# A change to a kernel

A Trainium2 kernel in raw Bass. Each change is traced through the code before it is run; then its result is given, and at the end why.

## The inputs

From the reference program:

~~~python
kernel_name = 'mk_gnn_resnorm_d4_gnn_r16_01fff4'
~~~

The reference program's inputs, by name, type and shape:

~~~text
x: float32 [6250, 128]
src: int32 [100000]
dst: int32 [100000]
edge_attr_3: float32 [100000, 3]
edge_weight: float32 [100000]
L0_gnn_W_att_w: float32 [128, 128]
L0_gnn_W_att_b: float32 [128]
L0_gnn_W1_w: float32 [128, 128]
L0_gnn_W1_b: float32 [128]
L0_gnn_W2_w: float32 [128, 128]
L0_gnn_W2_b: float32 [128]
L0_gnn_a: float32 [256, 1]
L1_gnn_Wq: float32 [128, 128]
L1_gnn_Wk: float32 [128, 128]
L1_gnn_Wv: float32 [128, 128]
L1_gnn_We: float32 [3, 4]
L1_gnn_Wo: float32 [128, 128]
L1_gnn_bo: float32 [128]
L1_gnn_Wm: float32 [256, 128]
L1_gnn_bm: float32 [128]
L2_gnn_We1: float32 [256, 64]
L2_gnn_be1: float32 [64]
L2_gnn_We2: float32 [64, 64]
L2_gnn_be2: float32 [64]
L2_gnn_Wn1: float32 [192, 128]
L2_gnn_bn1: float32 [128]
L2_gnn_Wn2: float32 [128, 128]
L2_gnn_bn2: float32 [128]
L3_gnn_W1: float32 [128, 128]
L3_gnn_b1: float32 [128]
L3_gnn_W2: float32 [128, 128]
L3_gnn_b2: float32 [128]
~~~

## The kernel

This version passes the check below. Parts that the changes do not touch are left out, as marked.

~~~python
import concourse.bass as bass
from concourse import mybir
from contextlib import ExitStack
F32 = mybir.dt.float32
BF16 = mybir.dt.bfloat16
I32 = mybir.dt.int32
U32 = mybir.dt.uint32
ALU = mybir.AluOpType
ACT = mybir.ActivationFunctionType
AX = mybir.AxisListType
P = 128
D = 128
N, E = 6250, 100000
ET = -(-E // P)
BT = 4
NT = -(-N // (P * BT)) * BT
NB = NT // BT
NP = NT * P
G = 4
RING = 4
USED = -(-N // P)
STEPS = -(-(ET + USED - 1) // (G * RING)) * G * RING
GROUPS = STEPS // G
ITERS = GROUPS // RING
SB = -(-STEPS // P)
COLS = SB * P
CG = 8
CRING = 12
CSLOTS = CG * CRING
# ... lines 30 to 34 left out
SPAN = RUN + 1
LONE = ET // SPAN
LONE_SLOTS = 12
SP_ROWS, ROW_REGS = 64, 16
RTILE_GROUPS = -(-(ET - LONE) // CG)
LONE_EVERY = RUN // CG
# ... lines 41 to 48 left out
def place_lag(k):
    t = CG * k + CG - USED
    return CRING - 1 - k + (dense(t) // CG if t >= 0 else -1)
# ... lines 52 to 57 stand in the diff
EH = 64
PAD_DST = 1 << 20
SORT = 8 * P
# ... lines 61 to 67 left out
class Chain:
    def __init__(self, eng, sem, base=0):
        self.eng, self.sem, self.base, self.n = eng, sem, base, 0
# ... lines 71 to 73 left out
    def wait(self):
        self.eng.wait_ge(self.sem, self.base + self.n)
def edge_rounds(eng, body):
    for g in range(RING):
        body(0, g, g, RING)
    with eng.Fori(1, ITERS - 1) as i:
        for g in range(RING):
            body(i, g, RING, RING)
    for g in range(RING):
        body(ITERS - 1, g, RING, RING - 1 - g)
def later(i, g, by):
    return i + (g + by) // RING, (g + by) % RING
def build(nc, x, edge_i, edge_f, W_att_w, W_att_b, W1_w, W1_b, W2_w, W2_b, a_vec,
# ... lines 87 to 89 left out
    with ctx:
        def sb(name, shape, dt=F32):
            return ctx.enter_context(nc.sbuf_tensor(name, shape, dt))
        early, early_sems = ExitStack(), []
        def sem(name, early_only=True):
            if early_only and early_sems is not None:
                early_sems.append(early.enter_context(nc.semaphore(name)))
                return early_sems[-1]
            return ctx.enter_context(nc.semaphore(name))
        def dram(name, shape):
            return nc.dram_tensor(name, shape, F32, kind="Internal").ap()
        t0 = dram("table_attention", [NP, 2 * D])
        t1 = dram("table_key_value", [NP, 2 * D])
# ... lines 103 to 107 left out
        step2_slot_dram = nc.dram_tensor("step2_slot_dram", [COLS], I32, kind="Internal").ap()
        step2_node_dram = nc.dram_tensor("step2_node_dram", [COLS], I32, kind="Internal").ap()
        step_need_dram = nc.dram_tensor("step_need_dram", [COLS], I32, kind="Internal").ap()
        step2_need_dram = nc.dram_tensor("step2_need_dram", [COLS], I32, kind="Internal").ap()
# ... lines 112 to 125 stand in the diff
        step_rows = arena[:, STEP_RING:STEP_RING + RING * G * AW].rearrange("p (s c) -> p s c", c=AW)
        assert STEP_RING - ONCE * AW >= NT * D + STEPS
        conv_ring = arena[:, 0:(CSLOTS + LONE_SLOTS) * D]
        LOOK2 = NT * 3 * EH // 2
        look2 = arena[:, 0:LOOK2].bitcast(BF16).rearrange("p (t c) -> p t c", t=NT)
        mlp_ring = arena[:, LOOK2:LOOK2 + CSLOTS * EH]
        rel_rows = arena[:, LOOK2 + CSLOTS * EH:LOOK2 + CSLOTS * EH + 2 * CG * P].bitcast(BF16).rearrange("p (k e) -> p k e", k=2)
        src_t = sb("src_t", [P, COLS], I32)
# ... lines 134 to 140 stand in the diff
        step_node = sb("step_node", [1, COLS], I32)
        idx_now = sb("idx_now", [P, CSLOTS], I32)
# ... lines 143 to 151 stand in the diff
        junk = sb("junk", [P, 2, G * D])
        put_i = sb("put_i", [P, RING, G], I32)
        iota_i = sb("iota_i", [P, P], I32)
        iota = sb("iota", [P, P])
# ... lines 156 to 208 left out
        kv_row = ew[0:1, 0:ET]
        last_i = key[0:1, 0:ET].bitcast(I32)
        tabf = tab[:, :, :].rearrange("p t c -> p (t c)")
        got_f = tabf[:, 0:SB * 4 * P].rearrange("p (b c) -> p b c", b=SB)
        lookf = look[:, :, :].rearrange("p t c -> p (t c)")
        got_if = arena[:, NT * D:NT * D + SB * 2 * P].rearrange("p (b c) -> p b c", b=SB)
        got_i = tabf[:, SB * 4 * P:SB * 6 * P].bitcast(I32).rearrange("p (b c) -> p b c", b=SB)
        bias = tabf[:, 0:COLS * H].rearrange("p (h s) -> p s h", h=H)
# ... lines 217 to 222 left out
        at = [0]
        def tab_rows(words, rows=P):
# ... lines 225 to 236 left out
        bank = [pair[n // 2][:, (n % 2) * 512:(n % 2 + 1) * 512] for n in range(8)]
# ... lines 238 to 248 left out
        zeros2 = wide[0:1, :, :, :].rearrange("p a b c -> p (a b c)")[:, P + 2 * CG * EH:2 * P + 3 * CG * EH].bitcast(BF16)[:, 0:512]
        hot8 = hotf[:, :, :, :].rearrange("p a b c -> p (a b c)").rearrange("p (k u e) -> p k u e", k=2, u=CG)
        step_slot = hot[:, :, :, :].rearrange("p a b c -> p (a b c)").bitcast(I32)[0:1, 0:STEPS]
        step_offset = hotT[:, :, :].rearrange("p a b -> p (a b)").bitcast(I32)[0:1, 0:STEPS]
        zeros = wide[0:1, 0, :, :].rearrange("p u c -> p (u c)").bitcast(BF16)[:, 0:512]
# ... lines 254 to 264 stand in the diff
        rounds = sem("gather_rounds", False)
        gathered = [sem(f"gathered{g}", False) for g in range(RING)]
# ... lines 267 to 273 stand in the diff
        X_FROM = [0, 2, 5, 9, NB]
# ... lines 275 to 283 stand in the diff
        rows_cleared, loaded_tiles, slots_done, tiles_ready, tiles_T = (
            sem("rows_cleared"), sem("loaded_tiles"), sem("slots_done"), sem("tiles_ready"), sem("tiles_T"))
# ... lines 286 to 294 left out
        l0_landed, l0_copied, tables_in, walk_made = (sem(f"l0_{n}") for n in ("landed", "copied", "tables_in", "walk_made"))
        tile_in = [sem(f"l0_tile_in{n}", False) for n in range(G)]
        FETCHED = 4
        assert STEP_RING - ONCE * AW + ONCE_FROM * AW >= NT * D + SB * 2 * P and FETCHED * G <= ONCE - ONCE_FROM
        def tile_landed(pool, j):
            pool.wait_ge(tile_in[j % G], 16 * G * (j // G + 1))
            pool.sem_inc(l0_landed, 1)
        def tile_group(pool, j):
            for u in range(G):
# ... lines 304 to 307 left out
                q_.indirect_dma_start(once_f[:, at:at + D + 2], None, t0, bass.IndirectOffsetOnAxis(
                    ap=src_t[:, t:t + 1].bitcast(U32), axis=0)).then_inc(tile_in[j % G], 16)
# ... lines 310 to 314 left out
        with nc.Block() as block:
            @block.sync
            def _(sp):
                with nc.allow_non_contiguous_dma(reason="last dst of each tile, step tables"):
                    sp.dma_start(last_i[:, :], edge_i[:, 2 * P - 1:2 * P].rearrange("t one -> one t")).then_inc(loaded_dst, 16)
# ... lines 320 to 325 left out
                    for b in range(NB):
                        if b == 3:
# ... lines 328 to 330 left out
                            sp.dma_start(step_tile_dram.rearrange("(b p) -> p b", p=P), walk_i[:, :]).then_inc(node_out, 16)
# ... lines 332 to 334 left out
                sp.dma_start(step_node[:, :], step_node_dram.rearrange("(one s) -> one s", one=1)).then_inc(node_in, 16)
                sp.wait_ge(rel1_made, 1)
                sp.dma_start(rel1_dram.rearrange("(b p e) -> p b e", p=P, b=SB), rel1_b).then_inc(rel1_out, 16)
                sp.wait_ge(node_in, 16)
            @block.gpsimd
# ... lines 340 to 346 stand in the diff
                    last = q_.memset(tT0[n][:, :, AW:2 * D], 0.0)
                last.then_inc(t0_padded, 1)
                pool.wait_ge(iota_made, 5)
                q_.affine_select(out=pick_last[:, :], in_=pick_last[:, :], compare_op=ALU.not_equal, fill=1.0,
                                 base=1 - P, pattern=[[0, P]], channel_multiplier=1).then_inc(pick_made, 1)
                q_.affine_select(out=ident[:, :], in_=ident[:, :], compare_op=ALU.not_equal, fill=1.0,
                                 base=0, pattern=[[-1, P]], channel_multiplier=1).then_inc(const_made, 1)
                pool.wait_ge(keys_done, 1)
                for b in range(SB):
                    at = bass.IndirectOffsetOnAxis(ap=put_i[:, :, :].rearrange("p a b -> p (a b)")[:, b:b + 1].bitcast(U32), axis=0)
                    q_.indirect_dma_start(got_i[:, b, :], None, edge_i, at).then_inc(steps_got, 16)
                    q_.indirect_dma_start(got_f[:, b, :], None, edge_f, at).then_inc(steps_got, 16)
# ... lines 359 to 361 left out
                pool.wait_ge(keys_made, 1)
# ... lines 363 to 366 left out
            def _(dve):
# ... lines 368 to 381 left out
                ch(v.memset(we2[0:EH, EH:P], 0.0))
                ch(v.memset(we2[EH:P, 0:EH], 0.0))
                dve.wait_ge(iota_made, 3)
                ch(v.tensor_copy(iota[:, :], iota_i[:, :]))
                ch(v.tensor_copy(part[:, :], part_i[:, :]))
# ... lines 387 to 393 stand in the diff
                ch(v.tensor_copy(junk[0:1, :, :].rearrange("p a b -> p (a b)")[:, 0:ET], last_i[:, :]))
                ch(v.tensor_copy(iota_b[:, :], iota[:, :]))
                ch.wait()
                v.tensor_add(kv_row[:, :], kv_row[:, :], junk[0:1, :, :].rearrange("p a b -> p (a b)")[:, 0:ET]).then_inc(tile_row_done, 1)
# ... lines 398 to 461 left out
                def step_slots():
                    slot = small[:, 2, SB:2 * SB]
# ... lines 464 to 498 left out
                for b in range(3, NB):
# ... lines 500 to 502 left out
                    elif b < 9:
                        next(keys_by_part)
                    else:
                        next(slots_by_part)
                assert next(keys_by_part, None) is None and next(slots_by_part, None) is None
# ... lines 508 to 521 stand in the diff
                dve.wait_ge(rel_kept, 2)
                dve.wait_ge(rel1_made, 1)
                steps_rel = rel[:, 0:STEPS]
# ... lines 525 to 531 left out
            def _(pe):
# ... lines 533 to 540 left out
                t_.matmul(bank[1][:, 0:ET - 512], ones[0:1, :], kv_row[:, 512:ET], start=True, stop=True).then_inc(keys_T, 1)
# ... lines 542 to 566 left out
                def turn_edges(n, rows, turned):
                    for b in range(SB):
                        last = t_.transpose(edge_plane(n, b), rows(b), ident[:, :])
                    last.then_inc(turned, 1)
                pe.wait_ge(w0_made, 6)
                turn(0)
                for b in range(NB):
                    project(b)
                    if b + 1 < NB:
                        turn(b + 1)
# ... lines 577 to 588 stand in the diff
                pe.wait_ge(ew_kept, 2)
                turn_edges(0, lambda b: got_f[:, b, 2 * P:3 * P], attr_T)
                pe.wait_ge(attr_kept, 2)
                turn_edges(1, lambda b: got_f[:, b, 3 * P:4 * P], attr_T)
            @block.scalar
            def _(act):
                def first(dst, src):
                    act.dma_start(dst, src).then_inc(loaded_first, 16)
                def turned(b):
# ... lines 598 to 600 left out
                    s_.copy(rT[:, b % 2, :], bank[4][:, :]).then_inc(xT_kept, 1)
# ... lines 602 to 608 left out
                for n in range(4):
                    start, end = X_FROM[n] * BT, X_FROM[n + 1] * BT
                    act.dma_start(xs[:, start:end, :], x.rearrange("(t p) d -> p t d", p=P)[:, start:end, :]).then_inc(loaded_x[n], 16)
# ... lines 612 to 616 left out
                s_.copy(b0[:, D + 1:D + 2], bank[5][:, 2:3]).then_inc(w0_made, 1)
                s_.copy(wad[:, 1:2], bank[5][:, 3:4]).then_inc(w0_made, 1)
                s_.copy(w2T[:, :], bank[4][:, D:2 * D]).then_inc(w0_made, 1)
                turned(0)
                act.wait_ge(w0_made, 6)
                for b in range(NB):
# ... lines 623 to 625 left out
                    s_.activation(dst_score[:, b * BT * P:(b + 1) * BT * P], bank[7][:, :], ACT.Identity, bias=wad[:, 1:2]).then_inc(score_kept, 1)
                act.wait_ge(rows_ready, 1)
                s_.copy(rel1_b, got_if[:, :, P:2 * P]).then_inc(rel1_made, 1)
                act.wait_ge(ew_T, 1)
                s_.copy(ew[:, 0:512], bank[0]).then_inc(ew_kept, 1)
                s_.copy(ew[:, 512:COLS], bank[1][:, 0:COLS - 512]).then_inc(ew_kept, 1)
                for n in range(3):
                    act.wait_ge(attr_T, n + 1)
                    c = bank[2 * (n + 1) % 4], bank[2 * (n + 1) % 4 + 1]
                    s_.copy(attr[n][:, 0:512], c[0]).then_inc(attr_kept, 1)
                    s_.copy(attr[n][:, 512:STEPS], c[1][:, 0:STEPS - 512]).then_inc(attr_kept, 1)
                act.wait_ge(rel_kept, 2)
                act.wait_ge(ew_kept, 2)
                for k in range(RING):
                    place_edges(k, k)
        def tiles(b):
# ... lines 642 to 664 stand in the diff
            eng.reg_load(regs[g % len(regs)], step_node[0:1, bass.ds(k * G, G)])
        def nodes_of(eng, regs, g):
            return [eng.snap(r, min_val=0, max_val=NT - 1) for r in regs[g % len(regs)]]
        def hots(g):
# ... lines 669 to 678 left out
        def norm_stats(ch, y, var):
            ch.eng.sem_inc(rounds, 1)
# ... lines 681 to 683 left out
            ch.eng.sem_inc(rounds, 1)
# ... lines 685 to 687 left out
        def factors(ch, b, std, factors_made):
            ch.eng.wait_ge(std, b + 1)
# ... lines 690 to 698 left out
        def root(act, b, var, std):
            act.wait_ge(var, b + 1)
            s_.activation(stat[:, :, 6], mv[:, :, 1], ACT.Sqrt, bias=eps[:, 0:1]).then_inc(std, 1)
        l0_logit, l0_wide, l0_sum, l0_v, l0_p, l0_bias = (
# ... lines 703 to 708 stand in the diff
        sort_got = sem("sort_got", False)
        sort_rows_out = sem("sort_rows_out")
        rel_out = junk[:, 1, :].bitcast(BF16)[:, 0:COLS]
# ... lines 712 to 718 left out
        with nc.Block() as block:
            @block.vector
            def _(dve):
                regs = node_regs(dve, "l0_node", RING)
                now_at = [0]
                def sorting():
                    ch = Chain(dve, sort_v)
                    now, then, other = key[:, :], sort_a, sort_b
# ... lines 727 to 750 left out
                    while k < SORT:
                        ch.wait()
                        first_merge(now, then, k, SORT)
                        now, then, other = then, (other if k == 2 else now), None
                        yield
                        d = k // 4
                        while d:
                            ch.wait()
                            merge(now, then, d)
                            now, then = then, now
# ... lines 761 to 768 left out
                    now, then = then, now
                    yield
                    d = half // 2
                    while d:
                        ch.wait()
                        merge(now, then, d)
                        now, then = then, now
# ... lines 776 to 779 left out
                    while k <= P:
                        turn()
                        now, then = then, now
# ... lines 783 to 786 left out
                        now, then = then, now
                        d = k // 4
                        while d:
# ... lines 790 to 792 left out
                            now, then = then, now
                            d //= 2
                        turn()
                        now, then = then, now
# ... lines 797 to 800 left out
                        now, then = then, now
                        d = half // 2
                        while d:
# ... lines 804 to 806 left out
                            now, then = then, now
# ... lines 808 to 810 left out
                    now, then = then, now
# ... lines 812 to 814 left out
                    columns = now.bitcast(I32)
# ... lines 816 to 835 left out
                    counts, e, node, base = (tiny[:, n, :] for n in range(4))
# ... lines 837 to 854 left out
                    for m in (8 * CSLOTS, 4 * CSLOTS, 2 * CSLOTS, CSLOTS):
                        yield
                        ch(v.tensor_scalar(out=counts, in0=e, scalar1=float(m), scalar2=float(-m), op0=ALU.is_ge, op1=ALU.mult))
# ... lines 858 to 864 stand in the diff
                    ch.wait()
                    v.tensor_copy(slot_i[:, :], e).then_inc(sort_slots, 1)
                    numbered.append(now_at[0])
                    assert now_at[0] < LOOKED_UP
# ... lines 869 to 887 left out
                    dve.sem_inc(sort_rel, 1)
# ... lines 889 to 960 left out
            def _(pool):
                loaded = [pool.alloc_register(f"l0_free{n}") for n in range(ROW_REGS)]
                bounded = pool.alloc_register("l0_free_at")
                for j in range(FETCHED, TILE_GROUPS):
# ... lines 965 to 970 left out
                    if j >= ONCE_GROUPS:
                        n = j - ONCE_GROUPS
                        if n % ROW_REGS == 0:
                            end = min(n + ROW_REGS, FREE_FROM)
                            pool.reg_load(loaded[0:end - n], free_at[:, n:end])
                        pool.reg_alu(bounded, loaded[n % ROW_REGS], 0, ALU.max)
                        pool.wait_ge(l0_copied, pool.snap(bounded, min_val=0, max_val=GROUPS - 1) + 1)
                        pool.sem_inc(rounds, 1)
# ... lines 979 to 981 left out
            def _(sp):
                regs = [sp.alloc_register(f"l0_tile{n}") for n in range(RING * G)]
                first, bounded, slot_reg = (sp.alloc_register(f"l0_{n}") for n in ("need", "need_bounded", "slot"))
                def copied(g, round_end):
                    sp.wait_ge(l0_rows[g], round_end)
                    sp.sem_inc(l0_copied, 1)
                def copies(m, steps, start):
                    sp.reg_load(regs, steps[0:1, bass.ds(m * RING * G - start, RING * G)])
                    for g in range(RING):
                        if not isinstance(m, int) or m:
                            sp.wait_ge(l0_wide, m * RING + g - RING + 1)
                        sp.reg_alu(first, regs[g * G + G - 1], 2, ALU.logical_shift_right)
                        sp.reg_alu(bounded, first, ONCE_FROM // G, ALU.max)
                        sp.wait_ge(l0_landed, sp.snap(bounded, min_val=ONCE_FROM // G, max_val=TILE_GROUPS + ONCE_FROM // G - 1) - (ONCE_FROM // G - 1))
                        sp.sem_inc(rounds, 1)
                        for u in range(G):
                            sp.reg_alu(slot_reg, regs[g * G + u], ONCE - 1, ALU.bitwise_and)
                            slot = sp.snap(slot_reg, min_val=0, max_val=ONCE - 1)
                            sp.dma_start(step_rows[:, g * G + u, 0:D + 2], once_f[:, bass.ds(slot * AW, D + 2)]).then_inc(l0_rows[g], 16)
                        if g:
# ... lines 1002 to 1007 stand in the diff
                    sp.wait_ge(slots_done, 1)
                    sp.dma_start(step_slot_dram.rearrange("(b p) -> p b", p=P), slot_i[:, :]).then_inc(slots_out, 16)
                    sp.dma_start(step_need_dram.rearrange("(b p) -> p b", p=P), need_i[:, :]).then_inc(slots_out, 16)
                sp.wait_ge(tables_in, 32)
                turn = EARLY_STEPS // (RING * G)
                copies(0, step_tile[0], 0)
                with sp.Fori(1, turn) as m:
                    copies(m, step_tile[0], 0)
# ... lines 1016 to 1022 stand in the diff
                def keep_turned(n, columns):
                    for h in range(2):
                        act.wait_ge(sort_T, 2 * n + h + 1)
                        s_.copy(columns[:, h * 512:(h + 1) * 512], bank[4 + h]).then_inc(sort_kept, 1)
# ... lines 1027 to 1142 left out
        with nc.Block() as block:
# ... lines 1144 to 1260 left out
            def _(act):
# ... lines 1262 to 1281 left out
                def keys_values(b):
# ... lines 1283 to 1286 left out
                    s_.copy(n1KV[b % 2][:, 2 * 2 * D:4 * 2 * D], bank[4][:, :]).then_inc(n1_kv_kept, 1)
# ... lines 1288 to 1303 left out
            def _(pool):
                pool.wait_ge(n1_hn, NB)
# ... lines 1306 to 1311 stand in the diff
                                 n1KV[b % 2].rearrange("p (t c) -> p t c", t=BT)).then_inc(t1_out[b % 2], 16)
                sp.wait_ge(t1_out[0], 16 * ((NB + 1) // 2))
                sp.wait_ge(t1_out[1], 16 * (NB // 2))
        (l1_placed, l1_away, l1_hot, l1_hotT, l1_q, l1_gm, l1_gmB, l1_neg, l1_p, l1_wide, l1_sum,
         l1_v) = (sem(f"l1_{n}") for n in (
# ... lines 1317 to 1321 left out
        with nc.Block() as block:
            @block.gpsimd
# ... lines 1324 to 1347 stand in the diff
                    if past:
                        act.wait_ge(l1_hot, k)
                    for u in range(G):
                        last = s_.activation(away[:, u * P:(u + 1) * P], iota[:, :], ACT.Abs, scale=-1.0,
                                             bias=rel_now[:, g * G + u:g * G + u + 1])
                    last.then_inc(l1_away, 1)
                def one_hot(i, g, past):
# ... lines 1355 to 1358 left out
                    s_.activation(flat(hotf[:, g, :, :]), away, ACT.Relu, scale=-1.0, bias=1.0).then_inc(l1_hot, 1)
                def weights(i, g):
                    act.wait_ge(l1_neg, i * RING + g + 1)
                    s_.activation(wide[:, g, :, D:AW], lg[:, g, 1, :].rearrange("p (u h) -> p u h", u=G), ACT.Exp,
                                  bias=small[:, g, 1:2])
                    s_.activation(small[:, g, 2:3], small[:, (g - 1) % RING, 1:2], ACT.Exp, scale=-1.0,
                                  bias=small[:, g, 1:2]).then_inc(l1_p, 1)
# ... lines 1366 to 1384 left out
            def _(pe):
                regs = node_regs(pe, "l1_q")
# ... lines 1387 to 1415 left out
            def _(dve):
                regs = node_regs(dve, "l1_node")
                L1 = 5
                def add(i, g, u, nodes):
# ... lines 1420 to 1425 left out
                    else:
                        dve.wait_ge(l1_sum, k + 1)
                        dve.wait_ge(l1_acc[G - 1], k + 2)
                        v.tensor_copy(neg_max[:, bass.ds(nodes[0], G)], small[:, g, 1:2].to_broadcast([P, G]))
                        v.scalar_tensor_tensor(out=here, in0=here, scalar=small[:, g, 2:3], in1=new,
                                               op0=ALU.mult, op1=ALU.add).then_inc(l1_acc[0], 1)
# ... lines 1432 to 1438 stand in the diff
                    v.tensor_scalar(out=hotT_f[:, g, :], in0=rel1_rows[:, g // 2, g % 2 * G * P:(g % 2 + 1) * G * P], scalar1=part[:, 0:1],
                                    scalar2=None, op0=ALU.is_equal).then_inc(l1_hotT, 1)
                def back(i, g):
                    nodes = nodes_of(dve, regs, g)
                    return lambda u: add(i, g, u, nodes)
                def step(i, g, past, left):
# ... lines 1445 to 1460 stand in the diff
                                              op0=ALU.mult, op1=ALU.max))
                    ch.wait()
                    v.reduce_max(small[:, g, 0:1], lg[:, g, 1, :], axis=AX.X).then_inc(l1_gm, 1)
                    if past:
# ... lines 1465 to 1479 left out
                dve.sem_inc(l1_acc[G - 1], 2)
# ... lines 1481 to 1483 left out
                edge_rounds(dve, step)
                widen(ITERS - 1, RING - 1)
                for g in range(1, RING):
                    load_nodes(dve, regs, (ITERS - 1) * RING + g, g)
# ... lines 1488 to 1494 stand in the diff
                for used in early_sems[0::4]:
                    sp.sem_clear(used)
# ... lines 1497 to 1774 left out
            sem(f"l2_{n}") for n in ("placed", "hotT", "look", "pre", "silu1", "silu1T", "silu1T_kept", "e", "silu2", "hot_sum", "sum", "acc"))
        l2_rel_in = [sem(f"l2_rel_in{n}") for n in range(2)]
        LB, ST, EB = bank[0:2], bank[2], bank[4]
        with nc.Block() as block:
# ... lines 1779 to 1797 left out
                def rows(k, n):
                    sp.dma_start(rel_rows[:, n, :], rel2_dram[bass.ds(k * CG * P, 2 * CG * P)].partition_broadcast(P)).then_inc(l2_rel_in[n], 16)
# ... lines 1800 to 1896 left out
            def _(dve):
                first = [dve.alloc_register(f"l2_node{g}") for g in range(2)]
                slots = [dve.alloc_register(f"l2_slot{u}") for u in range(CG)]
                need = [dve.alloc_register(f"l2_need{n}") for n in range(2)]
# ... lines 1901 to 1905 left out
                def before_silu(i, g, k):
# ... lines 1907 to 1910 left out
                    for u in range(CG):
                        slot = dve.snap(slots[u], min_val=0, max_val=CSLOTS - 1)
# ... lines 1913 to 1955 left out
        CHUNKS = [(0, 5), (5, 10), (10, NB)]
# ... lines 1957 to 1961 left out
        assert sorted(b for kind, b in ORDER if kind == HIDDEN) == list(range(NB)) == sorted(b for kind, b in ORDER if kind == TABLE)
# ... lines 1963 to 1965 left out
        with nc.Block() as block:
            @block.sync
            def _(sp):
# ... lines 1969 to 1975 stand in the diff
                sp.dma_start(lone_src.rearrange("one (n e) -> one n e", e=P),
                             edge_i[0:LONE * SPAN, :].rearrange("(one n r) c -> one n r c", one=1, r=SPAN)[:, :, RUN, 0:P]).then_inc(n3_slots, 16)
# ... lines 1978 to 2021 left out
            def _(pe):
# ... lines 2023 to 2040 left out
                def second(b):
# ... lines 2042 to 2059 left out
            def _(act):
# ... lines 2061 to 2081 left out
                for kind, b in ORDER:
# ... lines 2083 to 2087 left out
                    elif kind == ROOT:
                        first, end = CHUNKS[b]
                        act.wait_ge(n3_stats, end)
                        s_.activation(rs[:, first * BT:end * BT, 2], rs[:, first * BT:end * BT, 1], ACT.Sqrt,
                                      bias=eps[:, 0:1]).then_inc(n3_std, 1)
# ... lines 2093 to 2102 left out
        def convolution(name, table, table_out, settled_dve, settled_act, settled_sp, settled_pe=None, also_act=None, also_dve=None):
# ... lines 2104 to 2106 left out
            placed, tiles_landed, hot_made, summed, added, cleared, sp_row_in, act_row_in, sp_tile_in, act_tile_in = (
                sem(f"{name}_{n}") for n in ("placed", "landed", "hot", "sum", "acc", "cleared", "sp_row_in", "act_row_in", "sp_tile_in", "act_tile_in"))
# ... lines 2109 to 2454 left out
~~~

## The check

Each version is built for the chip and then run in the instruction-level simulator with its race detector on. The run must end, and the outputs must be finite and agree with the reference within bounds. A version can fail by a data race, a semaphore race, a deadlock, NaN or inf, wrong values, a read of memory that it has not written, or a refusal by the build. The simulator fills memory that was never written with NaN and refuses most reads of bytes that still belong to an earlier tile.

## Change 1, to the kernel above

~~~diff
--- before.py
+++ after.py
@@ -52,6 +52,9 @@
 TILE_GROUPS = -(-ET // G)
 ONCE, ONCE_FROM = 32, 8
 ONCE_GROUPS = ONCE // G
+TILES = TILE_GROUPS * G
+KV_SLOTS = 16
+KV_GROUPS = KV_SLOTS // G
 LOOKUP_AT = 188
 AW = 132
 H, HD = 4, 32
@@ -112,14 +115,18 @@
         rel1_dram = nc.dram_tensor("rel1_dram", [COLS * P], BF16, kind="Internal").ap()
         step_slot_dram = nc.dram_tensor("step_slot_dram", [COLS], I32, kind="Internal").ap()
         step_tile_dram = nc.dram_tensor("step_tile_dram", [COLS], I32, kind="Internal").ap()
+        free_dram = nc.dram_tensor("free_dram", [TILE_GROUPS], I32, kind="Internal").ap()
         step_node_dram = nc.dram_tensor("step_node_dram", [COLS], I32, kind="Internal").ap()
         xs = sb("x_nodes", [P, NT, D])
         acc_all = sb("acc", [P, NT + CG - BT, AW])
         acc = acc_all[:, 0:NT, :]
         tab = sb("tab", [P, NT, AW])
-        arena = sb("arena", [P, NT * 3 * D // 2 + RING * G * 2 * D])
+        ARENA = NT * 3 * D // 2 + RING * G * 2 * D
+        arena = sb("arena", [P, ARENA + COLS])
         look = arena[:, 0:NT * D].rearrange("p (t c) -> p t c", t=NT)
-        hotT_f = arena[:, NT * D:NT * D + RING * G * P].rearrange("p (a e) -> p a e", a=RING)
+        kv_slots = arena[:, NT * D:NT * D + KV_SLOTS * 2 * D]
+        kv_rows = arena[:, ARENA + COLS - RING * G * 2 * D:ARENA + COLS].rearrange("p (s d) -> p s d", s=RING * G)
+        assert NT * D + KV_SLOTS * 2 * D <= ARENA + COLS - RING * G * 2 * D
         ring = arena[:, NT * 3 * D // 2:NT * 3 * D // 2 + RING * G * 2 * D].rearrange("p (s d) -> p s d", s=RING * G)
         STEP_RING = NT * 3 * D // 2 + RING * G * 2 * D - RING * G * AW
         once_f = arena[:, STEP_RING - ONCE * AW:STEP_RING]
@@ -134,7 +141,7 @@
         dst_score = look[:, :, :].rearrange("p t c -> p (t c)")
         dis = sb("dis", [P, NT])
         neg_max = sb("neg_max", [P, NT + G - 1])
-        src_i = sb("src_i", [P, COLS], I32)
+        tile_numbers = arena[0:1, ARENA:ARENA + ET].bitcast(I32)
         rel = sb("rel", [P, COLS])
         ew = sb("ew", [P, COLS])
         key = sb("key", [P, SORT])
@@ -143,9 +150,11 @@
         rel_now = sb("rel_now", [P, CSLOTS])
         ew_now = sb("ew_now", [P, RING * CG])
         bias_now = sb("bias_now", [P, RING, G * H])
-        hot = sb("hot", [P, RING, G, P], BF16)
+        hots = sb("hots", [P, 2 * RING * G * P], BF16)
+        hot = hots[:, 0:RING * G * P].rearrange("p (a b c) -> p a b c", a=RING, b=G)
         hotf = sb("hotf", [P, RING, G, P])
-        hotT = sb("hotT", [P, RING, G * P], BF16)
+        hotT = hots[:, RING * G * P:2 * RING * G * P].rearrange("p (a e) -> p a e", a=RING)
+        hotT_f = hots.bitcast(F32)[:, :].rearrange("p (a e) -> p a e", a=RING)
         wide = sb("wide", [P, RING, G, AW])
         lg = sb("lg", [P, RING, 2, G * H])
         small = sb("small", [P, RING, 8 * G])
@@ -254,11 +263,14 @@
         step_need = hot[:, :, :, :].rearrange("p a b c -> p (a b c)").bitcast(I32)[0:1, STEPS:STEPS + CSTEP_GROUPS]
         lone_src = tabf[0:1, 0:LONE * P].bitcast(I32)
         rs_row = rs[0:1, :, :].rearrange("p a b -> p (a b)").bitcast(I32)
-        FREE_FROM = TILE_GROUPS - ONCE_GROUPS
+        FREE_FROM = TILE_GROUPS - KV_GROUPS
         EARLY_STEPS = (3 * D + 2 * AW) // (RING * G) * RING * G
         free_at = rs_row[:, 0:FREE_FROM]
         step_tile = [early_w[0:1, 0:EARLY_STEPS].bitcast(I32), rs_row[:, FREE_FROM:FREE_FROM + STEPS - EARLY_STEPS]]
         assert FREE_FROM + STEPS - EARLY_STEPS <= NT * 2 * H
+        kv_tables = tabf[0:1, COLS * H:COLS * H + STEPS + FREE_FROM].bitcast(I32)
+        kv_tile, kv_free = kv_tables[:, 0:STEPS], kv_tables[:, STEPS:STEPS + FREE_FROM]
+        assert COLS * H + STEPS + FREE_FROM <= NT * 3 * EH // 2
         walk_i = sb("walk_i", [P, SB], I32)
         slot_i = sb("slot_i", [P, SB], I32)
         need_i = sb("need_i", [P, SB], I32)
@@ -267,7 +279,6 @@
         conv_gathered = [sem(f"conv_gathered{g}", False) for g in range(CRING)]
         conv_count = [0] * CRING
         slots_out = sem("slots_out", False)
-        gcount = [0]
         v, s_, t_, q_ = nc.vector, nc.scalar, nc.tensor, nc.gpsimd
         loaded_dst, loaded_w, loaded_web = sem("loaded_dst"), sem("loaded_w"), sem("loaded_web")
         loaded_x = [sem(f"loaded_x{n}") for n in range(4)]
@@ -275,9 +286,9 @@
         iota_made, const_made = sem("iota_made"), sem("const_made")
         prep_v = sem("prep_vector")
         node_out, steps_got, keys_done, tiles_done = sem("node_out"), sem("steps_got"), sem("keys_done"), sem("tiles_done")
-        src_ready, rows_ready, keys_made = sem("src_ready"), sem("rows_ready"), sem("keys_made")
-        (src_T, src_kept, rel_T, rel_kept, ew_T, ew_kept, attr_T, attr_kept) = (
-            sem(f"rows_{n}") for n in ("src_T", "src_kept", "rel_T", "rel_kept", "ew_T", "ew_kept", "attr_T", "attr_kept"))
+        rows_ready, keys_made = sem("rows_ready"), sem("keys_made")
+        (rel_T, rel_kept, ew_T, ew_kept, attr_T, attr_kept) = (
+            sem(f"rows_{n}") for n in ("rel_T", "rel_kept", "ew_T", "ew_kept", "attr_T", "attr_kept"))
         w_T, w0_cleared, node_in = sem("w_T"), sem("w0_cleared"), sem("node_in")
         tile_row_done, keys_T = sem("tile_row_done"), sem("keys_T")
         sort_v, pick_made, t0_padded = sem("sort_vector"), sem("pick_made"), sem("t0_padded")
@@ -340,7 +351,7 @@
             def _(pool):
                 q_.iota(iota_i[:, :], pattern=[[1, P]], base=0, channel_multiplier=0).then_inc(iota_made, 1)
                 q_.iota(part_i[:, :], pattern=[[P, SB]], base=0, channel_multiplier=1).then_inc(iota_made, 1)
-                q_.iota(src_i[0:1, 0:ET], pattern=[[1, ET]], base=0, channel_multiplier=0).then_inc(iota_made, 1)
+                q_.iota(tile_numbers, pattern=[[1, ET]], base=0, channel_multiplier=0).then_inc(iota_made, 1)
                 q_.memset(ident[:, :], 0.0).then_inc(iota_made, 1)
                 q_.memset(pick_last[:, :], 0.0).then_inc(iota_made, 1)
                 for n in range(2):
@@ -387,7 +398,7 @@
                 ch(v.memset(ones[:, :], 1.0))
                 ch(v.memset(eps[:, :], EPS))
                 ch(v.memset(one_row[:, :], 1.0))
-                ch(v.tensor_copy(kv_row[:, :], src_i[0:1, 0:ET]))
+                ch(v.tensor_copy(kv_row[:, :], tile_numbers))
                 dve.wait_ge(loaded_dst, 16)
                 ch(v.tensor_scalar(out=last_i[:, :], in0=last_i[:, :], scalar1=7, scalar2=None, op0=ALU.logical_shift_right))
                 ch.wait()
@@ -508,14 +519,10 @@
                 ch(v.memset(neg_max[:, :], BIG))
                 ch(v.memset(top[:, :], -BIG))
                 dve.wait_ge(steps_got, 32 * SB)
-                v.tensor_copy(got_if[:, :, 0:P], got_i[:, :, 0:P]).then_inc(src_ready, 1)
                 for b in range(SB):
                     last = v.tensor_scalar(out=got_if[:, b, P:2 * P], in0=got_i[:, b, P:2 * P],
                                            scalar1=small[:, 3, b:b + 1], scalar2=None, op0=ALU.subtract)
                 last.then_inc(rows_ready, 1)
-                dve.wait_ge(src_T, 1)
-                v.tensor_copy(src_i[:, 0:512], bank[0]).then_inc(src_kept, 1)
-                v.tensor_copy(src_i[:, 512:COLS], bank[1][:, 0:COLS - 512]).then_inc(src_kept, 1)
                 dve.wait_ge(rel_T, 1)
                 v.tensor_copy(rel[:, 0:512], bank[2]).then_inc(rel_kept, 1)
                 v.tensor_copy(rel[:, 512:COLS], bank[3][:, 0:COLS - 512]).then_inc(rel_kept, 1)
@@ -577,12 +584,9 @@
                     score(b)
                     if b == 2:
                         turn_tiles()
-                pe.wait_ge(src_ready, 1)
-                turn_edges(0, lambda b: got_if[:, b, 0:P], src_T)
                 pe.wait_ge(tiles_kept, 1)
                 pe.wait_ge(rows_ready, 1)
                 turn_edges(1, lambda b: got_if[:, b, P:2 * P], rel_T)
-                pe.wait_ge(src_kept, 2)
                 turn_edges(0, lambda b: got_f[:, b, 0:P], ew_T)
                 pe.wait_ge(rel_kept, 2)
                 turn_edges(1, lambda b: got_f[:, b, P:2 * P], attr_T)
@@ -642,23 +646,6 @@
             return bass.ds(b * BT, BT)
         def flat(a):
             return a.rearrange("p a b -> p (a b)")
-        def arrived(eng, i, g):
-            eng.wait_ge(gathered[g], 16 * G * (gcount[0] + i + 1))
-        def place(k, g, placed, *columns):
-            for now, every in columns + ((idx_now, src_i),):
-                last = s_.copy(now[:, g * G:(g + 1) * G], every[:, bass.ds(k * G, G)])
-            last.then_inc(placed, 1)
-        def gather(pool, i, g, past, table, width, placed):
-            k = i * RING + g
-            pool.wait_ge(placed, k + 1)
-            if past >= 2:
-                j, h = later(i, g, -2)
-                pool.wait_ge(gathered[h], 16 * G * (gcount[0] + j + 1))
-            pool.sem_inc(rounds, 1)
-            for u in range(G):
-                slot = g * G + u
-                q_.indirect_dma_start(ring[:, slot, 0:width], None, table, bass.IndirectOffsetOnAxis(
-                    ap=idx_now[:, slot:slot + 1].bitcast(U32), axis=0)).then_inc(gathered[g], 16)
         def node_regs(eng, name, sets=2):
             return [[eng.alloc_register(f"{name}{j}{u}") for u in range(G)] for j in range(sets)]
         def load_nodes(eng, regs, k, g):
@@ -703,6 +690,8 @@
             sem(f"l0_{n}") for n in ("logit", "wide", "sum", "vector", "prob", "bias"))
         l0_acc = [sem(f"l0_acc{u}") for u in range(G)]
         l0_rows = [sem(f"l0_rows{g}") for g in range(RING)]
+        l1_rows = [sem(f"l1_rows{g}") for g in range(RING)]
+        l1_landed, l1_copied, l1_tables_in = (sem(f"l1_{n}") for n in ("landed", "copied", "tables_in"))
         (sort_rows, sort_T, sort_kept, sort_written, sort_last, sort_lastB, sort_steps, sort_rel, sort_relT, sort_slots, sort_nodes,
          sort_out) = (sem(f"sort_{n}") for n in (
              "rows", "T", "kept", "written", "last", "last_spread", "steps", "rel", "rel_T", "slots", "nodes", "out"))
@@ -858,7 +847,7 @@
                         ch.wait()
                         ch(v.tensor_add(e, e, counts))
                         ch.wait()
-                    dve.wait_ge(slots_out, 32)
+                    dve.wait_ge(slots_out, 48)
                     dve.wait_ge(sort_steps, 1)
                     ch(v.tensor_scalar(out=need_i[:, :], in0=put_i[:, :, :].rearrange("p a b -> p (a b)")[:, 0:SB], scalar1=3, scalar2=None,
                                        op0=ALU.logical_shift_right))
@@ -1002,6 +991,7 @@
                             copied(g - 1, m * (16 * G) + 16 * G)
                         elif not isinstance(m, int) or m:
                             copied(RING - 1, m * (16 * G))
+                sp.dma_start(free_dram[0:FREE_FROM].rearrange("(one n) -> one n", one=1), free_at).then_inc(slots_out, 16)
                 sp.dma_start(step_tile[0], step_tile_dram[0:EARLY_STEPS].rearrange("(one s) -> one s", one=1)).then_inc(tables_in, 16)
                 sp.dma_start(step_tile[1], step_tile_dram[EARLY_STEPS:STEPS].rearrange("(one s) -> one s", one=1)).then_inc(tables_in, 16)
                 with nc.allow_non_contiguous_dma(reason="step tables"):
@@ -1016,7 +1006,7 @@
                 with sp.Fori(turn, ITERS) as m:
                     copies(m, step_tile[1], EARLY_STEPS)
                 copied(RING - 1, ITERS * 16 * G)
-                sp.wait_ge(slots_out, 32)
+                sp.wait_ge(slots_out, 48)
             @block.scalar
             def _(act):
                 turns = {at: (n, columns) for n, (at, _, columns) in enumerate(turned)}
@@ -1306,6 +1296,8 @@
                 q_.memset(acc_all[:, :, :], 0.0)
             @block.sync
             def _(sp):
+                sp.dma_start(kv_tile, step_tile_dram[0:STEPS].rearrange("(one s) -> one s", one=1)).then_inc(l1_tables_in, 16)
+                sp.dma_start(kv_free, free_dram[0:FREE_FROM].rearrange("(one n) -> one n", one=1)).then_inc(l1_tables_in, 16)
                 for b in range(NB):
                     sp.wait_ge(n1_kv_kept, b + 1)
                     sp.dma_start(t1.rearrange("(t p) c -> p t c", p=P)[:, four(b), :],
@@ -1324,24 +1316,78 @@
             def _(pool):
                 pool.wait_ge(t1_out[0], 16 * ((NB + 1) // 2))
                 pool.wait_ge(t1_out[1], 16 * (NB // 2))
-                edge_rounds(pool, lambda i, g, past, left: gather(pool, i, g, past, t1, 2 * D, l1_placed))
+                pool.wait_ge(l1_tables_in, 32)
+                loaded = [pool.alloc_register(f"l1_free{n}") for n in range(ROW_REGS)]
+                bounded = pool.alloc_register("l1_free_at")
+                def half_landed(h):
+                    j, second = h // 2, h % 2
+                    before = 16 * TILES // RING if second else 0
+                    pool.wait_ge((tile_in if second else gathered)[j % RING], before + 32 * (j // RING + 1))
+                    pool.sem_inc(l1_landed, 1)
+                assert TILE_GROUPS % RING == 0 and G == RING == 4
+                for t in range(TILES):
+                    j = t // G
+                    if t % G == 0 and j >= KV_GROUPS:
+                        n = j - KV_GROUPS
+                        if n % ROW_REGS == 0:
+                            end = min(n + ROW_REGS, FREE_FROM)
+                            pool.reg_load(loaded[0:end - n], kv_free[:, n:end])
+                        pool.reg_alu(bounded, loaded[n % ROW_REGS], 0, ALU.max)
+                        pool.wait_ge(l1_copied, pool.snap(bounded, min_val=0, max_val=GROUPS - 1) + 1)
+                        pool.sem_inc(rounds, 1)
+                    if t % 2 and t >= 5:
+                        half_landed((t - 5) // 2)
+                    at = (t + ONCE_FROM) % KV_SLOTS * 2 * D
+                    q_.indirect_dma_start(kv_slots[:, at:at + 2 * D], None, t1, bass.IndirectOffsetOnAxis(
+                        ap=src_t[:, t:t + 1].bitcast(U32), axis=0)).then_inc((tile_in if t % G >= 2 else gathered)[j % RING], 16)
+                for h in range((TILES - 1 - 5) // 2 + 1, TILES // 2):
+                    half_landed(h)
             @block.sync
             def _(sp):
                 def rows(k, n):
                     sp.dma_start(rel1_rows[:, n, :], rel1_dram[bass.ds(k * G * P, 2 * G * P)].partition_broadcast(P)).then_inc(l1_rel_in[n], 16)
+                regs = [sp.alloc_register(f"l1_tile{n}") for n in range(RING * G)]
+                first, bounded, slot_reg = (sp.alloc_register(f"l1_{n}") for n in ("need", "need_bounded", "slot"))
+                def copies(m, later_rows=True):
+                    begun = not isinstance(m, int) or m > 0
+                    sp.reg_load(regs, kv_tile[0:1, bass.ds(m * RING * G, RING * G)])
+                    for g in range(RING):
+                        if g % 2 == 0 and (begun or g) and (g == 0 or later_rows):
+                            sp.wait_ge(l1_hotT, m * RING + g)
+                            sp.sem_inc(rounds, 1)
+                            rows(m * RING + g + 2, 1 - g // 2)
+                        if begun:
+                            sp.wait_ge(l1_wide, m * RING + g - RING + 1)
+                            sp.sem_inc(rounds, 1)
+                        if g:
+                            sp.wait_ge(l1_rows[g - 1], m * (16 * G) + 16 * G)
+                            sp.sem_inc(l1_copied, 1)
+                        elif begun:
+                            sp.wait_ge(l1_rows[RING - 1], m * (16 * G))
+                            sp.sem_inc(l1_copied, 1)
+                        sp.reg_alu(first, regs[g * G + G - 1], 1, ALU.logical_shift_right)
+                        sp.reg_alu(bounded, first, ONCE_FROM // 2, ALU.max)
+                        sp.wait_ge(l1_landed, sp.snap(bounded, min_val=ONCE_FROM // 2, max_val=(TILES + ONCE_FROM) // 2 - 1) - (ONCE_FROM // 2 - 1))
+                        sp.sem_inc(rounds, 1)
+                        for u in range(G):
+                            sp.reg_alu(slot_reg, regs[g * G + u], KV_SLOTS - 1, ALU.bitwise_and)
+                            slot = sp.snap(slot_reg, min_val=0, max_val=KV_SLOTS - 1)
+                            sp.dma_start(kv_rows[:, g * G + u, :], kv_slots[:, bass.ds(slot * (2 * D), 2 * D)]).then_inc(l1_rows[g], 16)
                 for n in range(2):
                     rows(2 * n, n)
-                with sp.Fori(1, ITERS) as i:
-                    for n in range(2):
-                        sp.wait_ge(l1_hotT, i * RING + 2 * n - 2)
-                        rows(i * RING + 2 * n, n)
+                sp.wait_ge(l1_tables_in, 32)
+                copies(0)
+                with sp.Fori(1, ITERS - 1) as m:
+                    copies(m)
+                copies(ITERS - 1, False)
+                sp.wait_ge(l1_rows[RING - 1], ITERS * 16 * G)
+                sp.sem_inc(l1_copied, 1)
             @block.scalar
             def _(act):
                 away = junk[:, 1, :]
                 def place1(k, g):
                     s_.copy(rel_now[:, g * G:(g + 1) * G], rel[:, bass.ds(k * G, G)])
-                    s_.copy(bias_now[:, g, :].rearrange("p (u h) -> p u h", h=H), bias[:, bass.ds(k * G, G), :])
-                    place(k, g, l1_placed)
+                    s_.copy(bias_now[:, g, :].rearrange("p (u h) -> p u h", h=H), bias[:, bass.ds(k * G, G), :]).then_inc(l1_placed, 1)
                 def far_away(i, g, past):
                     k = i * RING + g
                     act.wait_ge(l1_placed, k + 1)
@@ -1432,7 +1478,7 @@
                 def widen(i, g):
                     dve.wait_ge(l1_p, i * RING + g + 1)
                     v.tensor_tensor(out=wide[:, g, :, 0:D].rearrange("p u (h d) -> p u h d", h=H),
-                                    in0=ring[:, g * G:(g + 1) * G, D:2 * D].rearrange("p u (h d) -> p u h d", h=H),
+                                    in0=kv_rows[:, g * G:(g + 1) * G, D:2 * D].rearrange("p u (h d) -> p u h d", h=H),
                                     in1=wide[:, g, :, D:AW].unsqueeze(3).to_broadcast([P, G, H, HD]), op=ALU.mult).then_inc(l1_wide, 1)
                 def turned_hot(i, g):
                     dve.wait_ge(l1_rel_in[g // 2], 16 * (i + 1))
@@ -1445,16 +1491,17 @@
                     k = i * RING + g
                     ch = Chain(dve, l1_v, L1 * k + 1)
                     add_step = back(*later(i, g, -3)) if past >= 3 else lambda u: None
-                    arrived(dve, i, g)
+                    dve.wait_ge(l1_rows[g], 16 * G * (i + 1))
                     dve.wait_ge(l1_q, k + 1)
                     prod = junk[:, 0, :]
                     ch(v.tensor_tensor(out=prod.rearrange("p (u d) -> p u d", u=G), in0=QB[g % 2][:, :].rearrange("p (u d) -> p u d", u=G),
-                                       in1=ring[:, g * G:(g + 1) * G, 0:D], op=ALU.mult))
+                                       in1=kv_rows[:, g * G:(g + 1) * G, 0:D], op=ALU.mult))
                     add_step(0)
                     ch.wait()
                     ch(v.tensor_reduce(out=lg[:, g, 0, :], in_=prod.rearrange("p (a d) -> p a d", d=HD), axis=AX.X, op=ALU.add))
                     add_step(1)
                     ch.wait()
+                    dve.wait_ge(l1_placed, k + 1)
                     ch(v.tensor_add(lg[:, g, 0, :], lg[:, g, 0, :], bias_now[:, g, :]))
                     ch.wait()
                     ch(v.scalar_tensor_tensor(out=lg[:, g, 1, :], in0=lg[:, g, 0, :], scalar=0.2, in1=lg[:, g, 0, :],
@@ -1488,7 +1535,6 @@
                     add_step = back(ITERS - 1, g)
                     for u in range(G):
                         add_step(u)
-        gcount[0] += ITERS
         with nc.Block() as block:
             @block.sync
             def _(sp):
@@ -1969,7 +2015,7 @@
                 for b in range(NB):
                     sp.wait_ge(n3_t_kept, b + 1)
                     sp.dma_start(t3.rearrange("(t p) c -> p t c", p=P)[:, four(b), :], acc[:, four(b), 0:D]).then_inc(t3_out, 16)
-                sp.wait_ge(slots_out, 32)
+                sp.wait_ge(slots_out, 48)
                 sp.dma_start(step_slot, step_slot_dram[0:STEPS].rearrange("(one s) -> one s", one=1)).then_inc(n3_slots, 16)
                 with nc.allow_non_contiguous_dma(reason="one entry per group of steps"):
                     sp.dma_start(step_need, step_need_dram[0:STEPS].rearrange("(one k u) -> one k u", one=1, u=CG)[:, :, CG - 1]).then_inc(n3_slots, 16)
~~~

### Trace

1. Hunks in order.
- New TILES, KV_SLOTS, KV_GROUPS.
- `free_dram`; arena grows by COLS words; `kv_slots`, `kv_rows`; `hotT_f` leaves the arena.
- `src_i` dropped, `tile_numbers` in the arena tail; `hot`, `hotT`, `hotT_f` become views of `hots`.
- FREE_FROM now uses KV_GROUPS; `kv_tile`, `kv_free` in `tabf`.
- `gcount`, `src_ready`, `src_T`, `src_kept`, `place`, `gather`, `arrived` removed; one transpose pass removed.
- `l1_rows`, `l1_landed`, `l1_copied`, `l1_tables_in` added; `slots_out` waits go from 32 to 48.
- Layer-1 pool gathers each tile once; SP copies slots to `kv_rows`; DVE reads `kv_rows` and waits `l1_placed`.

2. Constants. ET = 782, NT = 52, NB = 13, STEPS = 52*16 = 832, GROUPS = 208, ITERS = 52, SB = 7, COLS = 896, TILE_GROUPS = 196, TILES = 784, FREE_FROM = 192 (was 188), EARLY_STEPS = 640.

3. Space. ARENA = 9984 + 4096 = 14080 words, and the tail ends at 14976. The arena gains 896 words and `src_i` gives back 896; `hots` has 4096 BF16 elements, the sum of the old `hot` and `hotT`. The SBUF total is therefore level.

4. Do the arena views collide? `kv_slots` is 6656 to 10752 and `kv_rows` 10880 to 14976; the printed assert holds. `look` ends at 6656. In the first block `once_f` ends at STEP_RING = 11968, and the tail from 14080 holds `tile_numbers` alone among printed views. Where `rel1_rows` lives is left out; if it sat at 8704 to 9984 it would collide, and no printed line says so.

5. `hotT_f` is 2048 F32 words over all of `hots`. Could layer 1 still use `hot` or `hotT`? The printed layer-1 code writes `hotf` and `hotT_f` only, and the step tables in `hot` are loaded later by the n3 block. The later `def hots(g)` rebinds the name, but the three views were already built from the tensor, so the shadowing is harmless.

6. `tile_numbers`: the third iota writes it, and DVE runs `dve.wait_ge(iota_made, 3)` before `tensor_copy(kv_row, tile_numbers)`. Written before read, under the same view.

7. Removed transposes. Banks 0 and 1 were first retaken after `src_ready`; now `turn_edges(0, ... ew_T)` takes them after `rows_ready`, which DVE issues later than the old point and after `steps_got`. The removed `src_kept` wait guarded only the removed bank copies. `got_if[:, :, 0:P]` loses its writer, and the printed readers use only P:2*P.

8. FREE_FROM in layer 0. The pool's j runs to 195, so n runs to 187; at n = 176, `end` = min(192, 192) and 16 registers are loaded instead of 12. Entries 188 to 191 must be filled; the writer is left out, but `free_at` is itself sliced by FREE_FROM, and tile group 191 ends at tile 767, below ET. The `rs` row needs 192+192 = 384 of 416 words.

9. `slots_out`. SP issues `free_dram` (16), then slot and need (32): 48 in all. DVE's reuse wait, the block-end wait and the n3 wait are all 48, so none can pass on a partial mixture. The free DMA needs no later event, so DVE cannot block it. `step_tile[1]` lands at 192 onwards in `rs_row`, clear of `free_at`.

10. `kv_tile` and `kv_free` are words 3584 to 4608 of `tabf`; `bias` ends at 3584. They are loaded in the n1 block from `step_tile_dram` and `free_dram`, the latter complete by the previous block's `sp.wait_ge(slots_out, 48)`. Both layer-1 readers, pool and SP, wait `l1_tables_in` 32. Other n1 users of those `tab` words, if any, are left out.

11. Slot agreement. Gather: tile 0 goes to (0+8)%16 = 8, tile 8 to 0, tile 783 to 791%16 = 7. SP uses `regs & 15`, and layer 0's arithmetic shows the table holds tile+8. Landing: (tile+8)>>1 minus 3 gives half+1; tile 0 waits 1, tile 781 waits 391. There are 392 halves, so every wait can be met.

12. Do the pool's counts match? t = 5 closes half 0, t = 7 half 1, t = 783 half 389; the tail loop closes 390 and 391. First halves use `gathered[j%4]`, with 32 per trip. Second halves use `tile_in`, whose layer-0 total is 49 groups*64 = 3136 = 16*784//4, the printed `before`. The Trainium skill's page on DMA says completion counts of two transfers in flight on one semaphore mix, so only full totals count. Here each wait asks for both transfers, and the next use of that semaphore is at group j+4, about eleven tiles after the wait. No mixture.

13. Can pool and SP deadlock? Pool at group j waits `l1_copied >= free_at[j-4]+1`. Say that last step group is F. It contains a tile no later than 4j-13, so its last tile is at most 4j-10. By then pool has announced halves through (4j-6)//2 = 2j-3, that is tiles through 4j-5. For j = 4: tiles through 11 announced, at most 6 needed. The announcement lag of five tiles is covered.

14. SP must also announce F before blocking on the next landing. In stage k, the order is `l1_hotT`, `l1_wide`, then `l1_rows` of k-1 and `sem_inc(l1_copied, 1)`, then `l1_landed`. The copied count precedes the landing wait. The wide wait asks k-3, meaning group k-4 is widened, which needs rows already sent. The hotT wait asks for groups through k-1, whose rows are already issued; the exact step calling `turned_hot` is left out, but q of k-1 needs it before step k-1 can finish.

15. Relative rows. Initial pairs 0 and 2 are issued. m=0, g=2 waits hotT 2 and sends pair 4 to slot 0; m=1, g=0 waits 4 and sends 6 to slot 1; m=51, g=0 sends 206 to slot 1; g=2 is suppressed. Each pair appears once, after its predecessor in that slot was consumed. The last read ends at 206*512+1024 = 106496, below 114688.

16. `kv_rows` hazards. The slot for k is rewritten after group k-4's `widen`, which follows that group's key product through `ch.wait()`. DVE waits `l1_rows[g] >= 64*(i+1)`: four copies of 16. The next increments on that semaphore follow `l1_wide`, hence follow DVE's wait. `kv_slots` is rewritten only after completed copies, since `l1_copied` follows the full `l1_rows` wait.

17. `bias_now` lost the transitive order through the gather; `dve.wait_ge(l1_placed, k + 1)` now stands before its read, and the increment sits on the bias copy itself. It adds no Chain count, so L1 = 5 stands.

18. Columns 782 and 783 of `src_t` are gathered in layer 1. Layer 0's wait of 16*G for group 195 requires four gathers there too, though its index line is left out. Register and semaphore limits for the four net new semaphores and added registers cannot be formed from the page.

19. Weighing: no printed line yields a fault. The riskiest new access is the gather overwriting a `kv_slots` entry while SP may still be copying it; `pool.wait_ge(l1_copied, ...)`, fed after `sp.wait_ge(l1_rows[g - 1], ...)`, closes it. Residual risk lies in unseen views (`rel1_rows`, `tab_rows`) and builder limits. The forecast is a pass.

Verdict before the run: it passes the check (chance of passing: 75 in 100).

### Result

The version passed the check. It also gave the right result on a Trainium2 chip.

## Why change 1 passed

A near version deadlocked:

~~~text
DeadlockException: Deadlock detected!
simulate(): machine quiescent with 14 timeline(s) still parked — deadlock:
  Core 0: PL waits for an instruction of its own.
  The program has branches, so an instruction said to be still to come may never run.
  Core 0: PL is stuck at I-28805 (EventSemaphore, just before kernel.py:1341): l0_tile_in0 (Sem171) is 3168 and must be >= 12576. PL I-28859 (DMACopy, kernel.py:1341) would add 16, but comes 32 instructions after this wait, on the same engine; 95 more instructions would add to it.
[cut]
~~~

From that version to this one:

~~~diff
--- before.py
+++ after.py
@@ -1322,5 +1322,5 @@
                 def half_landed(h):
                     j, second = h // 2, h % 2
-                    before = 4 * G * TILES if second else 0
+                    before = 16 * TILES // RING if second else 0
                     pool.wait_ge((tile_in if second else gathered)[j % RING], before + 32 * (j // RING + 1))
                     pool.sem_inc(l1_landed, 1)
~~~

The easiest place to break is the reuse of `tile_in` in layer 1 without clearing it. Layer 0 already leaves a count there: 196 groups of four gathers over four semaphores put 196 increments of 16, that is 3136, on each. `half_landed` must start from that figure. `before = 16 * TILES // RING` gives 16*784//4 = 3136, and the first second-half wait is 3136 + 32 = 3168.

The near version wrote `4 * G * TILES`, 12544, so the same wait asked for 12576. Its message shows exactly this: `l0_tile_in0` is 3168 and must be at least 12576. The value 3168 also confirms the baseline plus the two gathers of tiles 2 and 3. The remaining increments are later on the same Pool queue: one named gather and 95 more, together 96 of the 98 that layer 1 adds to this semaphore. Even all of them reach only 3136 + 98*16 = 4704, so the wait could never be met.

The rule comes from the code and the message: a wait on a reused, uncleared semaphore must start from the count left on it, and where its own engine issues the increments that it awaits, they must come before the wait. The chip run also gave the right result.

The trace in hindsight. The forecast was right. Step 12 decided it: it derived 3136 from layer 0 and matched it to `before`, the very line the near version had wrong. Steps 13 and 14 close the slot-reuse cycle, and their counts hold when redone (for j = 4, tiles through 11 announced, at most 6 needed). 

Steps 4, 8, 10, 14 and 18 leaned on left-out lines: the place of `rel1_rows`, the writer of `free_at`, other users of `tab`, the call of `turned_hot` and the index columns. Step 11 inferred the table's offset of 8 from layer 0's arithmetic. The pass settles the build limits of step 18, and shows no fault from the other doubts in this run.

To carry over. When a later phase reuses a semaphore without clearing it, count the increments the earlier phase left on that one semaphore, not on the whole array, and check that the first wait equals that count plus the new increments that it awaits.
